# A change to a kernel

A Trainium2 kernel in raw Bass. Each change is traced through the code before it is run; then its result is given, and at the end why.

## The inputs

From the reference program:

~~~python
kernel_name = 'mk_vit_tower_cls_d1_tok_img512_r4_ab0b83'
~~~

The reference program's inputs, by name, type and shape:

~~~text
x: float32 [64, 3, 224, 224]
cls_tok: float32 [1, 1, 128]
L0_tok_conv_w: float32 [768, 128]
L0_tok_conv_b: float32 [128]
L0_tok_cls_token: float32 [1, 1, 128]
L0_tok_pos_embed: float32 [1, 197, 128]
L0_tok_ln1_w: float32 [4, 128]
L0_tok_ln1_b: float32 [4, 128]
L0_tok_qkv_w: float32 [4, 128, 384]
L0_tok_qkv_b: float32 [4, 384]
L0_tok_proj_w: float32 [4, 128, 128]
L0_tok_proj_b: float32 [4, 128]
L0_tok_ln2_w: float32 [4, 128]
L0_tok_ln2_b: float32 [4, 128]
L0_tok_fc1_w: float32 [4, 128, 256]
L0_tok_fc1_b: float32 [4, 256]
L0_tok_fc2_w: float32 [4, 256, 128]
L0_tok_fc2_b: float32 [4, 128]
L0_tok_norm_w: float32 [128]
L0_tok_norm_b: float32 [128]
L0_attn_Wq: float32 [128, 128]
L0_attn_Wk: float32 [128, 128]
L0_attn_Wv: float32 [128, 128]
L0_attn_Wo: float32 [128, 128]
L0_attn_pW1: float32 [64, 1]
L0_attn_pb1: float32 [64]
L0_attn_pW2: float32 [1, 64]
L0_attn_pb2: float32 [1]
L0_ffn_Wq: float32 [128, 1024]
L0_ffn_bq: float32 [1024]
L0_ffn_keys: float32 [8, 2, 64, 64]
L0_ffn_w_down: float32 [4096, 128]
L0_ffn_w_up: float32 [4096, 128]
~~~

## The kernel

This version passes the check below. Parts that the changes do not touch are left out, as marked.

~~~python
from contextlib import ExitStack
import concourse.bass as bass
from concourse import mybir
ALU = mybir.AluOpType
ACT = mybir.ActivationFunctionType
AX = mybir.AxisListType
F32 = mybir.dt.float32
DIM = 128
HEADS = 8
HD = DIM // HEADS
HID = 256
PATCHES = 196
TOK = PATCHES + 1
C = 99
W = 2 * C
# ... lines 16 to 25 left out
class Count:
    made = []
    def __init__(self, sem, per):
        self.sem, self.per = sem, per
        Count.made.append(self)
    def after(self, it, k):
        return it * self.per + (k + 1)
def start(nc):
    with nc.Block() as block:
        @block.gpsimd
        def _(pool):
            for count in Count.made:
                pool.sem_inc(count.sem, 1)
    Count.made.clear()
def build_tower(nc, ctx, B, DEPTH, x_in, base_in, convw_in, layer_in, h, ident):
    NG = B // G
    sb = lambda name, shape: ctx.enter_context(nc.sbuf_tensor(name, shape, F32))
    sem = lambda name: ctx.enter_context(nc.semaphore(name))
    XB = 3
    with ExitStack() as c2:
# ... lines 46 to 75 left out
        def _(dve):
            nc.vector.memset(xbuf[:, :, :, PATCHES:W], 0.0).then_inc(x_pad, 1)
            dve.wait_ge(consts_loaded, 32)
            nc.vector.tensor_tensor(base[:, 0], base[:, 0], base[:, 1], ALU.add).then_inc(base_done, 1)
            dve.wait_ge(base_done, 1)
            for i in range(B):
                dve.wait_ge(emb_done, i + 1)
                nc.vector.tensor_tensor(h[:, i], emb[i % 2][:], base[:, 0], ALU.add).then_inc(emb_taken, 1)
    BF16 = mybir.dt.bfloat16
    NPAIR = 2
    with ExitStack() as c2:
        sb = lambda name, shape, dt=F32: c2.enter_context(nc.sbuf_tensor(name, shape, dt))
# ... lines 88 to 90 left out
        mv = sb("mv", [C, 2, G, 2, 2])
        rstd = sb("rstd", [C, 2, G, 2])
# ... lines 93 to 132 left out
        after = [("next S", j, p) for j in range(EARLY) for p in range(4)]
# ... lines 134 to 141 left out
        SEAT = {"S": 0, "ST": 1}
# ... lines 143 to 153 left out
        filled = sem("filled")
        spare = sem("spare")
        stats_done = [Count(sem(f"stats_done{n}"), 2 * G) for n in range(2)]
        mv_done = [Count(sem(f"mv_done{n}"), 1) for n in range(2)]
        veps_done = [Count(sem(f"veps_done{n}"), 1) for n in range(2)]
        rstd_done = [Count(sem(f"rstd_done{n}"), 1) for n in range(2)]
        z_done = [Count(sem(f"z_done{n}"), G) for n in range(2)]
# ... lines 161 to 174 left out
        def steps(eng, front, rest_of_front=None):
            with eng.Fori(0, DEPTH) as layer:
                eng.wait_ge(wts_loaded, layer * 16 + 16)
                eng.sem_inc(spare, 1)
# ... lines 179 to 185 left out
        def upto(eng, count, it, k):
            eng.wait_ge(count.sem, count.after(it, k))
# ... lines 188 to 264 left out
        def _(pe):
            pe.wait_ge(filled, 6)
# ... lines 267 to 272 left out
            def rows(ps, a, src, col, done):
# ... lines 274 to 298 left out
                mm.then_inc(pair_ready[SEAT["S"]].sem, 1)
# ... lines 300 to 308 left out
            def attend(it, f, par, j, half):
                if half == 0:
                    free(pe, it, "av", j, 0)
                    if j % 2 == 0:
                        ftaken(pe, f, "v", j // 2)
                ps = WK[place[("av", j, 0)][0]]
                seat_taken(pe, it, "ST", j, 2 * half + 1)
                for kc in range(2):
                    keys = C if kc == 0 else TOK - C
                    for g in range(4):
                        hd = 4 * half + g
                        mm = nc.tensor.matmul(ps[32 * g:32 * g + 32, half * W:half * W + W], vaug[0:keys, par, j, kc, hd, :],
                                              probs[0:keys, hd // 2, hd % 2, kc, :], start=(kc == 0), stop=(kc == 1),
                                              skip_group_check=True)
                mm.then_inc(av_half.sem if half == 0 else is_ready("av", j, 0), 1)
            def turn(it, j):
                ps = free(pe, it, "turn", j)
                taken(pe, it, "av", j, 0)
                for qc in range(2):
                    for half in range(2):
                        n = 2 * qc + half
                        mm = nc.tensor.transpose(ps[0:C, n * 128:n * 128 + 128], oraw[:, j % 2, half, qc * C:qc * C + C], ident[:])
                mm.then_inc(is_ready("turn", j), 1)
# ... lines 332 to 397 left out
        def _(act):
            A = nc.scalar
            def front(f, piece):
                if piece == 0:
                    for a in range(G // 2):
                        ps = fready(act, f, "ln1", a)
                        A.activation(flat(yT[:, 0, 2 * a:2 * a + 2, :]), ps[:, 0:2 * W], ACT.Identity,
                                     scale=wts[:, LN1W:LN1W + 1], bias=wts[:, LN1B:LN1B + 1]).then_inc(is_ftaken("ln1", a), 1)
# ... lines 406 to 409 left out
                for t, (name, b) in enumerate((("q", QB), ("k", KB))):
                    ps = fready(act, f, name, a)
                    A.activation(flat(parts[:, t, 0, 2 * a:2 * a + 2, :]), ps[:, 0:2 * W], ACT.Identity,
                                 bias=wts[:, b:b + 1]).then_inc(high_done.sem, 1)
# ... lines 414 to 427 left out
            for it, f, img, next_img, par in steps(act, layer_front, rest_of_front):
                for i in range(G + 1):
                    for p in range(4):
                        if i < G:
# ... lines 432 to 436 left out
                            A.activation(probs[:, p].rearrange("p h k w -> p h (k w)"), ps[:, :, 0:2 * W], ACT.Exp,
                                         scale=float(HD) ** -0.5).then_inc(pair_taken[SEAT["ST"]].sem, 1)
# ... lines 439 to 448 left out
                for a in range(G // 2):
                    ps = ready(act, it, "oT", a)
                    A.copy(flat(oT[:, 2 * a:2 * a + 2, :]), ps[:, 0:2 * W]).then_inc(is_taken("oT", a), 1)
                for a in range(G // 2):
                    ps = ready(act, it, "ln2", a)
                    A.activation(flat(yT[:, 1, 2 * a:2 * a + 2, :]), ps[:, 0:2 * W], ACT.Identity,
                                 scale=wts[:, LN2W:LN2W + 1], bias=wts[:, LN2B:LN2B + 1]).then_inc(is_taken("ln2", a), 1)
                    for hh in range(2):
                        ps = ready(act, it, "f1", a, hh)
                        A.activation(flat(gT[:, a, hh]), ps[:, 0:2 * W], ACT.Gelu,
                                     bias=wts[:, F1B + hh:F1B + hh + 1]).then_inc(is_taken("f1", a, hh), 1)
# ... lines 460 to 462 left out
        def _(dve):
            V = nc.vector
            V.memset(ks[STACK:STACK + PARTS], 1.0).then_inc(filled, 1)
            V.memset(vaug[:, :, :, :, :, 0:HD + 1], 1.0).then_inc(filled, 1)
            V.memset(vaug[:, :, :, :, :, HD + 1:32], 0.0).then_inc(filled, 1)
            V.tensor_copy(identb[:], ident[:]).then_inc(filled, 1)
            def statistics(it, img, n):
                for j in range(G):
                    for c in range(2):
                        V.bn_stats(stats[:, n, j, c, :], h[:, img + j, c, :]).then_inc(stats_done[n].sem, 1)
                upto(dve, stats_done[n], it, 2 * G)
                dve.sem_inc(spare, 1)
                for j in range(G):
                    for c in range(2):
                        agg = V.bn_aggr(mv[:, n, j, c, :], stats[:, n, j, c, :])
                agg.then_inc(mv_done[n].sem, 1)
            def normalise(it, img, n):
                upto(dve, rstd_done[n], it, 1)
                for j in range(G):
                    for c in range(2):
                        zz = V.tensor_scalar(z[:, n, j, c, :], h[:, img + j, c, :], mv[:, n, j, c, 0:1],
                                             rstd[:, n, j, c:c + 1], ALU.subtract, ALU.mult)
                    zz.then_inc(z_done[n].sem, 1)
            def front(f, par, a):
                pair = slice(2 * a, 2 * a + 2)
                for t, (name, b) in enumerate((("q", QB), ("k", KB))):
# ... lines 489 to 498 left out
                    V.tensor_tensor(part(2), rs, part(1), ALU.subtract).then_inc(low_done.sem, 1)
# ... lines 500 to 508 left out
            def layer_front(f, img, par):
                statistics(f, img, 0)
                normalise(f, img, 0)
# ... lines 512 to 515 left out
            def maxima(f, j, pairs=range(4)):
                for p in pairs:
                    ps = seat_ready(dve, f, "S", j, p)
                    V.tensor_reduce(negmax[:, j, :, 2 * p:2 * p + 2].rearrange("p q h -> p h q"),
                                    ps[:, :, 0:2 * W].rearrange("p h (q k) -> p h q k", q=2)[:, :, :, 0:TOK],
                                    axis=AX.X, op=ALU.max, negate=True).then_inc(pair_taken[SEAT["S"]].sem, 1)
# ... lines 522 to 524 left out
            def add_to_h(it, img, name, n, a):
# ... lines 526 to 528 left out
                hp = h[:, bass.ds(img + 2 * a, 2), :, :].rearrange("p i c d -> p (i c d)")
                V.tensor_tensor(hp, hp, ps[0:C, :], ALU.add).then_inc(is_taken(name, a), 1)
            for it, f, img, next_img, par in steps(dve, layer_front, rest_of_front):
                dve.sem_inc(spare, 1)
                for j in range(EARLY, G):
                    maxima(f, j)
                statistics(f + 1, next_img, 0)
                for i in range(G):
                    if i >= 1:
                        taken(dve, it, "turn", i - 1)
                    ps = ready(dve, it, "turn", i)
                    pv = ps[0:C, :].rearrange("p (n e) -> p n e", e=32)
                    V.reciprocal(rsum[:].rearrange("p q h g -> p (q h g)"), pv[:, :, HD]).then_inc(rsum_done.sem, 1)
                    upto(dve, rsum_done, it, i + 1)
                    V.tensor_tensor(o[:, i].rearrange("p q (h e) -> p (q h) e", e=HD), pv[:, :, 0:HD],
                                    rsum[:].rearrange("p q h (g o) -> p (q h g) o", o=1).to_broadcast([C, 2 * HEADS, HD]),
                                    ALU.mult).then_inc(is_taken("turn", i), 1)
                    if i == 0:
                        normalise(f + 1, next_img, 0)
                    if i in (1, 2):
                        front(f + 1, 1 - par, i - 1)
                for a in range(G // 2):
                    add_to_h(it, img, "proj", 0, a)
                taken(dve, it, "proj", G // 2 - 1)
                dve.sem_inc(spare, 1)
                statistics(it, img, 1)
                maxima(f + 1, 0, [0, 1])
                normalise(it, img, 1)
                maxima(f + 1, 0, [2, 3])
                maxima(f + 1, 1)
                for a in range(G // 2):
                    add_to_h(it, img, "f2", 1, a)
                taken(dve, it, "f2", G // 2 - 1)
                dve.sem_inc(spare, 1)
        @block.gpsimd
        def _(pool):
            P = nc.gpsimd
            P.memset(neghalf[:], -0.5).then_inc(filled, 1)
            P.memset(rstd[:], 0.0).then_inc(filled, 1)
            pool.wait_ge(filled, 6)
            def deviations(it, n):
                upto(pool, mv_done[n], it, 1)
                pool.sem_inc(spare, 1)
                P.tensor_scalar(rstd[:, n], mv[:, n, :, :, 1], EPS, None, ALU.add).then_inc(veps_done[n].sem, 1)
                upto(pool, veps_done[n], it, 1)
                P.tensor_tensor(rstd[:, n], rstd[:, n], neghalf[:], ALU.pow).then_inc(rstd_done[n].sem, 1)
            def add_bias(img, n, col):
                pool.sem_inc(spare, 1)
                hp = h[:, bass.ds(img, G), :, :].rearrange("p i c d -> p (i c) d")
                P.tensor_tensor(hp, hp, wts[0:C, col:col + 128].rearrange("p (n d) -> p n d", n=1)
                                .to_broadcast([C, 2 * G, DIM]), ALU.add).then_inc(bias_added[n].sem, 1)
            def split_max(f, j):
                seat_taken(pool, f, "S", j, 3)
                pool.sem_inc(spare, 1)
                m = negmax[:, j]
                for n, op in enumerate((lambda: P.tensor_copy(mparts[:, j, :, 0], m),
                                        lambda: P.tensor_tensor(mrest[:, 0], m, mparts[:, j, :, 0], ALU.subtract),
                                        lambda: P.tensor_copy(mparts[:, j, :, 1], mrest[:, 0]),
                                        lambda: P.tensor_tensor(mrest[:, 1], mrest[:, 0], mparts[:, j, :, 1], ALU.subtract),
# ... lines 588 to 590 left out
                    pool.sem_inc(spare, 1)
            def layer_front(f, img, par):
# ... lines 593 to 598 left out
            for it, f, img, next_img, par in steps(pool, layer_front, rest_of_front):
                upto(pool, z_done[0], f, G)
                add_bias(img, 0, PB)
# ... lines 602 to 605 left out
                upto(pool, z_done[1], it, G)
                add_bias(img, 1, F2B)
                split_max(f + 1, 1)
def build_norm(nc, B, normw_in, cls_in, h):
    with ExitStack() as ctx:
        sb = lambda name, shape: ctx.enter_context(nc.sbuf_tensor(name, shape, F32))
        sem = lambda name: ctx.enter_context(nc.semaphore(name))
        wb = sb("norm_wb", [C, 2, DIM])
        stats = sb("n_stats", [C, G, 2, 6])
        mv = sb("n_mv", [C, G, 2, 2])
        rstd = sb("n_rstd", [C, G, 2])
        neghalf = sb("n_neghalf", [C, G, 2])
        z = sb("n_z", [C, 2, G, 2, DIM])
        loaded, spare, filled, cls_stored = sem("norm_loaded"), sem("n_spare"), sem("n_filled"), sem("cls_stored")
        stats_done = Count(sem("n_stats_done"), 2 * G)
        mv_done = Count(sem("n_mv_done"), 1)
        veps_done = Count(sem("n_veps_done"), 1)
        rstd_done = Count(sem("n_rstd_done"), 1)
        z_done = Count(sem("n_z_done"), 1)
        scaled = Count(sem("n_scaled"), 1)
        shifted = Count(sem("n_shifted"), 1)
        start(nc)
        block = ctx.enter_context(nc.Block())
        @block.sync
        def _(sp):
            sp.dma_start(wb[:], normw_in).then_inc(loaded, 16)
            sp.wait_ge(shifted.sem, shifted.after(B // G, 0))
            sp.dma_start(h[C - 1:C, :, 1, :], cls_in).then_inc(cls_stored, 16)
            sp.wait_ge(cls_stored, 16)
        @block.vector
        def _(dve):
            def statistics(it, img):
                for j in range(G):
                    for c in range(2):
                        nc.vector.bn_stats(stats[:, j, c, :], h[:, img + j, c, :]).then_inc(stats_done.sem, 1)
                dve.wait_ge(stats_done.sem, stats_done.after(it, 2 * G))
                dve.sem_inc(spare, 1)
                for j in range(G):
                    for c in range(2):
                        agg = nc.vector.bn_aggr(mv[:, j, c, :], stats[:, j, c, :])
                agg.then_inc(mv_done.sem, 1)
            dve.wait_ge(loaded, 16)
            statistics(0, 0)
            with dve.Fori(0, B // G) as it:
                dve.wait_ge(rstd_done.sem, rstd_done.after(it, 1))
                for j in range(G):
                    for c in range(2):
                        zz = nc.vector.tensor_scalar(z[:, 0, j, c, :], h[:, it * G + j, c, :], mv[:, j, c, 0:1],
                                                     rstd[:, j, c:c + 1], ALU.subtract, ALU.mult)
                zz.then_inc(z_done.sem, 1)
                statistics(it + 1, (it + 1) % (B // G) * G)
                dve.wait_ge(z_done.sem, z_done.after(it, 1))
                row = lambda n: wb[:, n:n + 1, :].to_broadcast([C, 2 * G, DIM])
                nc.vector.tensor_tensor(z[:, 1].rearrange("p j c d -> p (j c) d"), z[:, 0].rearrange("p j c d -> p (j c) d"),
                                        row(0), ALU.mult).then_inc(scaled.sem, 1)
                dve.wait_ge(scaled.sem, scaled.after(it, 1))
                nc.vector.tensor_tensor(h[:, bass.ds(it * G, G), :, :].rearrange("p j c d -> p (j c) d"),
                                        z[:, 1].rearrange("p j c d -> p (j c) d"), row(1), ALU.add).then_inc(shifted.sem, 1)
                dve.wait_ge(shifted.sem, shifted.after(it, 1))
                dve.sem_inc(spare, 1)
        @block.gpsimd
        def _(pool):
            nc.gpsimd.memset(neghalf[:], -0.5).then_inc(filled, 1)
            pool.wait_ge(filled, 1)
            with pool.Fori(0, B // G + 1) as it:
                pool.wait_ge(mv_done.sem, mv_done.after(it, 1))
                pool.sem_inc(spare, 1)
                nc.gpsimd.tensor_scalar(rstd[:], mv[:, :, :, 1], EPS, None, ALU.add).then_inc(veps_done.sem, 1)
                pool.wait_ge(veps_done.sem, veps_done.after(it, 1))
                nc.gpsimd.tensor_tensor(rstd[:], rstd[:], neghalf[:], ALU.pow).then_inc(rstd_done.sem, 1)
AQ, AK, AV, AO = 0, 128, 256, 384
AMASK = 640
# ... lines 678 to 684 stand in the diff
        wts = sb("a_wts", [128, ANW])
# ... lines 686 to 706 stand in the diff
        ZK = ctx.enter_context(nc.psum_tensor("a_ZK", [128, 512], F32))
# ... lines 708 to 718 stand in the diff
        q_ready = Count(sem("a_q_ready"), 1)
        q_taken = Count(sem("a_q_taken"), 1)
        k_ready = Count(sem("a_k_ready"), 1)
# ... lines 722 to 736 stand in the diff
        added = Count(sem("a_added"), 1)
        start(nc)
        block = ctx.enter_context(nc.Block())
        steps = lambda eng: eng.Fori(0, B // 2)
        def upto(eng, count, n, k):
            eng.wait_ge(count.sem, count.after(n, k))
        @block.sync
        def _(sp):
            sp.dma_start(wts[:], attw_in).then_inc(loaded, 16)
        @block.tensor
        def _(pe):
            def front(n):
                upto(pe, z_done, n, 1)
                upto(pe, k_taken, n, 0)
                for c in range(2):
                    mm = nc.tensor.transpose(z_ps[:, c * C:c * C + C], z[:, c, :], ident[0:C, 0:C])
                mm.then_inc(z_turned.sem, 1)
                upto(pe, zT_done, n, 1)
                upto(pe, v_taken, n, 0)
                nc.tensor.matmul(q_ps, wts[:, AQ:AQ + 128], zT[:], start=True, stop=True).then_inc(q_ready.sem, 1)
# ... lines 757 to 799 stand in the diff
                    for half in range(2):
                        mm = nc.tensor.matmul(PR[:, c * 128:c * 128 + 128], oT[:, half, c * C:c * C + C],
                                              wts[:, AO + 128 * half:AO + 128 * half + 128],
                                              start=(half == 0), stop=(half == 1))
                mm.then_inc(proj_ready.sem, 1)
            pe.wait_ge(loaded, 16)
            for n in range(2):
                front(n)
                values(n)
            with steps(pe) as it:
                for par in range(2):
                    n = it * 2 + par
                    front(n + 2)
                    back(n, par)
# ... lines 814 to 819 stand in the diff
                nc.scalar.copy(zT[:], z_ps).then_inc(zT_done.sem, 1)
                upto(act, q_ready, n, 1)
                for hd in range(HEADS):
                    cp = nc.scalar.activation(qm[:, hd], q_ps, ACT.Identity, scale=wts[:, AMASK + hd:AMASK + hd + 1])
                cp.then_inc(q_taken.sem, 1)
# ... lines 825 to 859 stand in the diff
                    magnitudes(n + 2, par)
                    back(n)
                    values(n + 2, par)
# ... lines 863 to 936 stand in the diff
                    V.tensor_tensor(hp, hp, PR[:, 0:2 * DIM], ALU.add).then_inc(added.sem, 1)
                    upto(dve, added, n, 1)
                    dve.sem_inc(spare, 1)
        @block.gpsimd
# ... lines 941 to 959 stand in the diff
            weigh(0, 0)
            with steps(pool) as it:
# ... lines 962 to 968 stand in the diff
NP = 32
TG = 36
GROUPS = ((0, 32), (32, 64), (64, C))
UNIT = 16
def build_ffn(nc, B, ffnq_in, ffnk_in, ffnb_in, iota_in, wdown_in, wup_in, h, ident):
    BF16 = mybir.dt.bfloat16
    U32 = mybir.dt.uint32
    R = SEG * TK
    units = []
    for g, (t0, t1) in enumerate(GROUPS):
        for t in range(t0, t1, UNIT):
            units.append((g, t, min(t + UNIT, t1)))
    per_group = [sum(1 for u in units if u[0] == g) for g in range(len(GROUPS))]
    with ExitStack() as ctx:
        sb = lambda name, shape, dt=F32: ctx.enter_context(nc.sbuf_tensor(name, shape, dt))
        sem = lambda name: ctx.enter_context(nc.semaphore(name))
        bank = lambda name: ctx.enter_context(nc.psum_tensor(name, [128, 512], F32))
        wd = sb("f_wd", [DIM, NP, 128])
        wu = sb("f_wu", [128, NP, DIM])
        wc = sb("f_wc", [128, 2 * HEADS * FK])
        bc = sb("f_bc", [C, 2 * HEADS * FK])
        iota = sb("f_iota", [128, 128, TG], BF16)
        stats = sb("f_stats", [C, 2, 6])
        mv = sb("f_mv", [C, 2, 2])
        rstd = sb("f_rstd", [C, 2])
        neghalf = sb("f_neghalf", [C, 2])
        z = sb("f_z", [C, 2, DIM])
        zT = sb("f_zT", [128, 2, W])
        sc = sb("f_sc", [C, 2, HEADS, 2, FK])
        top = sb("f_top", [C, SEG, 2, TK])
        topi = sb("f_topi", [C, SEG, 2, TK], U32)
        topf = sb("f_topf", [C, SEG, 2, TK])
        pairs = sb("f_pairs", [C, SEG, TK, TK])
        best = sb("f_best", [C, SEG, TK])
        besti = sb("f_besti", [C, SEG, TK], U32)
        rank = sb("f_rank", [C, 2, SEG, TK], U32)
        rankf = sb("f_rankf", [C, 2, SEG, TK])
        pick = sc[:].rearrange("p c h s k -> p (c h s k)").rearrange("p (d s k a) -> p d s k a", d=2, s=SEG, k=TK)
        got = sb("f_got", [C, 2, SEG, TK])
        goti = sb("f_goti", [C, 3, R], U32)
        gotf = sb("f_gotf", [C, 2, R])
        cols = sb("f_cols", [C, 3, R])
        ex = sb("f_ex", [C, 3, SEG, TK])
        esum = sb("f_esum", [C, 2, SEG])
# ... lines 1013 to 1018 left out
        IN = [bank(f"f_IN{i}") for i in range(2)]
        AA = [bank(f"f_AA{i}") for i in range(2)]
# ... lines 1021 to 1024 left out
        place = {u: (n % 2, n // 2) for n, u in enumerate(uses)}
        work_ready = [Count(sem(f"f_work_ready{b}"), 3) for b in range(2)]
        work_taken = [Count(sem(f"f_work_taken{b}"), 3) for b in range(2)]
        loaded, big_loaded, spare, filled = sem("f_loaded"), sem("f_big_loaded"), sem("f_spare"), sem("f_filled")
# ... lines 1029 to 1031 left out
        mv_done = Count(sem("f_mv_done"), 1)
        veps_done = Count(sem("f_veps_done"), 1)
        rstd_done = Count(sem("f_rstd_done"), 1)
        z_done = Count(sem("f_z_done"), 1)
# ... lines 1036 to 1050 left out
        def upto(eng, count, it, k):
            eng.wait_ge(count.sem, count.after(it, k))
# ... lines 1053 to 1063 left out
        with ExitStack() as c2:
            qt = c2.enter_context(nc.sbuf_tensor("f_qt", [FK, 2 * HEADS, DIM], F32))
            kt = c2.enter_context(nc.sbuf_tensor("f_kt", [FK, 2 * HEADS, FK], F32))
            bt = c2.enter_context(nc.sbuf_tensor("f_bt", [FK, 2 * HEADS, C], F32))
            numbers = c2.enter_context(nc.sbuf_tensor("f_numbers", [128, 128], F32))
            block = c2.enter_context(nc.Block())
# ... lines 1070 to 1091 left out
            def _(dve):
                for n in range(4):
                    dve.wait_ge(comp_ready, n + 1)
                    src = (IN + AA)[n]
                    dst = (wc, bc)[n // 2]
                    rows = (128, C)[n // 2]
                    nc.vector.tensor_copy(dst[:, (n % 2) * 512:(n % 2) * 512 + 512], src[0:rows, :]).then_inc(comp_taken, 1)
                dve.wait_ge(big_loaded, 48)
                nc.vector.tensor_copy(iota[:], numbers[:].rearrange("p (i o) -> p i o", o=1).to_broadcast([128, 128, TG]))
                nc.vector.memset(idx[:], 0.0).then_inc(filled, 1)
                nc.vector.memset(part[:], 0.0).then_inc(filled, 1)
# ... lines 1103 to 1106 left out
        block = ctx.enter_context(nc.Block())
        steps = lambda eng: eng.Fori(0, B // 2)
        @block.tensor
        def _(pe):
            def scores(fr, par):
                ps = free(pe, fr, "z")
                upto(pe, z_done, fr, 1)
                for c in range(2):
                    mm = nc.tensor.transpose(ps[:, c * C:c * C + C], z[:, c, :], ident[0:C, 0:C])
# ... lines 1116 to 1122 left out
            def turn_cols(fr):
                ps = free(pe, fr, "idx")
                upto(pe, cols_done, fr, 1)
                for k in range(3):
                    mm = nc.tensor.transpose(ps[:, k * C:k * C + C], cols[:, k, :], ident[0:C, 0:C])
# ... lines 1128 to 1176 left out
        def _(act):
            def copy_z(fr, par):
                ps = ready(act, fr, "z")
                nc.scalar.copy(zT[:, par, :], ps[:, 0:W]).then_inc(work_taken[place["z"][0]].sem, 1)
# ... lines 1181 to 1185 left out
            with steps(act) as it:
                for par in range(2):
# ... lines 1188 to 1190 left out
                    act.sem_inc(spare, 1)
# ... lines 1192 to 1197 left out
                    nc.scalar.copy(outT[:], OT[:, 0:W]).then_inc(out_taken.sem, 1)
# ... lines 1199 to 1202 left out
        def _(dve):
# ... lines 1204 to 1209 left out
            def met(fr):
                upto(dve, dve_step, fr, n_step[0])
                dve.sem_inc(spare, 1)
# ... lines 1213 to 1215 left out
            def statistics(fr, img):
                for c in range(2):
                    V.bn_stats(stats[:, c, :], h[:, img, c, :]).then_inc(stats_done.sem, 1)
                upto(dve, stats_done, fr, 2)
                dve.sem_inc(spare, 1)
                for c in range(2):
                    agg = V.bn_aggr(mv[:, c, :], stats[:, c, :])
                agg.then_inc(mv_done.sem, 1)
            def normalise(fr, img):
                upto(dve, rstd_done, fr, 1)
                for c in range(2):
                    zz = V.tensor_scalar(z[:, c, :], h[:, img, c, :], mv[:, c, 0:1], rstd[:, c:c + 1], ALU.subtract, ALU.mult)
                zz.then_inc(z_done.sem, 1)
            def copy_scores(fr):
                for k in range(4):
                    c, f = k // 2, k % 2
                    ps = ready(dve, fr, f"s{k}")
                    V.tensor_tensor(sc[:, c, 4 * f:4 * f + 4].rearrange("p h s k -> p (h s k)"), ps[0:C, :],
                                    bc[:, 512 * f:512 * f + 512], ALU.add).then_inc(work_taken[place[f"s{k}"][0]].sem, 1)
            def best_keys(fr):
                taken(dve, fr, "s2")
                taken(dve, fr, "s3")
                dve.sem_inc(spare, 1)
# ... lines 1239 to 1254 left out
            def pair_numbers(fr):
                met(fr)
                V.tensor_tensor(ex[:, 0], best[:], best[:, :, 0:1].to_broadcast([C, SEG, TK]), ALU.subtract).then_inc(diff_done.sem, 1)
# ... lines 1258 to 1273 left out
            def add_up(fr):
                met(fr)
                mark(V.tensor_reduce(got[:].rearrange("p d s k -> p (d s k)"), pick.rearrange("p d s k a -> p (d s k) a"),
                                     axis=AX.X, op=ALU.add))
            def places(fr):
# ... lines 1279 to 1292 left out
                V.scalar_tensor_tensor(cols[:, 0, :], gotf[:, 0, :], float(FK), got[:, 0].rearrange("p s k -> p (s k)"),
                                       ALU.mult, ALU.add).then_inc(cols_done.sem, 1)
# ... lines 1295 to 1330 left out
            dve.wait_ge(filled, 3)
# ... lines 1332 to 1342 left out
            with steps(dve) as it:
                for par in range(2):
# ... lines 1345 to 1369 left out
                    V.tensor_tensor(hp, hp, BK[0:C, 0:2 * DIM], ALU.add).then_inc(added.sem, 1)
                    upto(dve, added, n, 1)
                    dve.sem_inc(spare, 1)
        @block.gpsimd
        def _(pool):
            def deviations(fr):
                upto(pool, mv_done, fr, 1)
                pool.sem_inc(spare, 1)
                nc.gpsimd.tensor_scalar(rstd[:], mv[:, :, 1], EPS, None, ALU.add).then_inc(veps_done.sem, 1)
                upto(pool, veps_done, fr, 1)
                nc.gpsimd.tensor_tensor(rstd[:], rstd[:], neghalf[:], ALU.pow).then_inc(rstd_done.sem, 1)
            def hot_weights(n, g):
                upto(pool, hotc_done[g], n, 1)
                pool.sem_inc(spare, 1)
                t0 = GROUPS[g][0]
                for pt in range(3):
                    nc.gpsimd.tensor_tensor(hotp[:, g % 2, pt], hotc[:, g % 2],
                                            part[:, pt:pt + 1, t0:t0 + TG].to_broadcast([128, NP, TG]),
                                            ALU.mult).then_inc(hotp_done[g].sem, 1)
            nc.gpsimd.memset(neghalf[:], -0.5).then_inc(filled, 1)
            pool.wait_ge(filled, 3)
# ... lines 1391 to 1393 left out
            with steps(pool) as it:
                for par in range(2):
# ... lines 1396 to 1399 left out
                    pool.sem_inc(spare, 1)
                    hot_weights(n, 2)
                    hot_weights(n + 1, 0)
def build(nc, B, DEPTH, x_in, base_in, convw_in, layer_in, ident_in, normw_in, cls_in, attw_in, ffnq_in, ffnk_in, ffnb_in, iota_in, wdown_in, wup_in, out):
    with ExitStack() as ctx:
        h = ctx.enter_context(nc.sbuf_tensor("h", [C, B, 2, DIM], F32))
        ident = ctx.enter_context(nc.sbuf_tensor("ident", [128, 128], F32))
        ident_loaded = ctx.enter_context(nc.semaphore("ident_loaded"))
        with nc.Block() as block:
            @block.sync
            def _(sp):
                sp.dma_start(ident[:], ident_in).then_inc(ident_loaded, 16)
# ... lines 1412 to 1417 left out
        with ExitStack() as c2:
            stored = c2.enter_context(nc.semaphore("stored"))
# ... lines 1420 to 1428 left out
def lay_out(inputs, B):
# ... lines 1430 to 1462 left out
    at = np.zeros((128, ANW), f)
    at[:, AQ:AQ + 128], at[:, AK:AK + 128], at[:, AV:AV + 128] = a("Wq").T, a("Wk").T, a("Wv").T
    for hd in range(HEADS):
        gr, half = hd % 4, hd // 4
# ... lines 1467 to 1479 left out
def kernel(**inputs):
    import concourse.bacc as bacc
    from concourse.bass_utils import run_bass_kernel_spmd
    B = inputs["x"].shape[0]
# ... lines 1484 to 1490 left out
~~~

## The check

Each version is built for the chip and then run in the instruction-level simulator with its race detector on. The run must end, and the outputs must be finite and agree with the reference within bounds. A version can fail by a data race, a semaphore race, a deadlock, NaN or inf, wrong values, a read of memory that it has not written, or a refusal by the build. The simulator fills memory that was never written with NaN and refuses most reads of bytes that still belong to an earlier tile.

## Change 1, to the kernel above

~~~diff
--- before.py
+++ after.py
@@ -678,7 +678,14 @@
 ANW = 648
 TOPK = W // 10
 SEG = 2 * HEADS
+ROWS = HEADS * W
+AT = -(-ROWS // 128)
+AU = -(-AT // 2)
 def build_attention(nc, B, attw_in, h, ident):
+    rows = [min(128, ROWS - 128 * t) for t in range(AT)]
+    tiles_of = [range(2 * u, min(2 * u + 2, AT)) for u in range(AU)]
+    halves = (range(0, (AT + 1) // 2), range((AT + 1) // 2, AT))
+    last_unit = [-(-(W * (hd + 1)) // 256) for hd in range(HEADS)]
     with ExitStack() as ctx:
         sb = lambda name, shape: ctx.enter_context(nc.sbuf_tensor(name, shape, F32))
         sem = lambda name: ctx.enter_context(nc.semaphore(name))
@@ -686,21 +693,23 @@
         stats = sb("a_stats", [C, 2, 6])
         mv = sb("a_mv", [C, 2, 2])
         rstd = sb("a_rstd", [C, 2])
+        nmean = sb("a_nmean", [C, 2])
+        shift = sb("a_shift", [C, 2])
         neghalf = sb("a_neghalf", [C, 2])
         z = sb("a_z", [C, 2, DIM])
         zT = sb("a_zT", [128, W])
         qm = sb("a_qm", [128, HEADS, W])
         kT = sb("a_kT", [128, W])
         v = sb("a_v", [C, 2, 2, 144])
-        mag = sb("a_mag", [C, 2, SEG, W])
-        left = sb("a_left", [C, 2, SEG, W])
-        total = sb("a_total", [C, 2, SEG])
-        top = sb("a_top", [C, SEG, 24])
-        small = sb("a_small", [C, 6, SEG])
-        wgt = sb("a_wgt", [C, SEG, W])
-        wT = sb("a_wT", [C, 2, 2, W])
+        mag = sb("a_mag", [128, 2, AT, W])
+        left = sb("a_left", [128, 2, AT, W])
+        total = sb("a_total", [128, 2, AT])
+        top = sb("a_top", [128, AT, 24])
+        small = sb("a_small", [128, 4, AT])
+        wgt = sb("a_wgt", [128, AT, W])
+        wT = sb("a_wT", [C, 2, ROWS])
         oT = sb("a_oT", [128, 2, W])
-        SC = [ctx.enter_context(nc.psum_tensor(f"a_SC{i}", [C, 512], F32)) for i in range(2)]
+        SC = [ctx.enter_context(nc.psum_tensor(f"a_SC{i}", [128, 512], F32)) for i in range(2)]
         WT = [ctx.enter_context(nc.psum_tensor(f"a_WT{i}", [C, 512], F32)) for i in range(2)]
         OT = ctx.enter_context(nc.psum_tensor("a_OT", [128, 512], F32))
         PR = ctx.enter_context(nc.psum_tensor("a_PR", [C, 512], F32))
@@ -708,11 +717,14 @@
         QV = ctx.enter_context(nc.psum_tensor("a_QV", [128, 512], F32))
         z_ps, k_ps = ZK[:, 0:W], ZK[:, 256:256 + W]
         q_ps, v_ps = QV[:, 0:W], QV[0:C, 256:512]
+        q_rows = qm[:].rearrange("p h w -> p (h w)")
         loaded, spare, filled = sem("a_loaded"), sem("a_spare"), sem("a_filled")
         stats_done = Count(sem("a_stats_done"), 2)
         mv_done = Count(sem("a_mv_done"), 1)
+        nmean_done = Count(sem("a_nmean_done"), 1)
         veps_done = Count(sem("a_veps_done"), 1)
         rstd_done = Count(sem("a_rstd_done"), 1)
+        shift_done = Count(sem("a_shift_done"), 1)
         z_done = Count(sem("a_z_done"), 1)
         z_turned = Count(sem("a_z_turned"), 1)
         zT_done = Count(sem("a_zT_done"), 1)
@@ -722,15 +734,16 @@
         k_taken = Count(sem("a_k_taken"), 1)
         v_ready = Count(sem("a_v_ready"), 1)
         v_taken = Count(sem("a_v_taken"), 1)
-        scores_ready = Count(sem("a_scores_ready"), HEADS)
-        mag_done = Count(sem("a_mag_done"), HEADS)
-        found = Count(sem("a_found"), 3)
-        cleared = Count(sem("a_cleared"), 4)
-        coef_done = Count(sem("a_coef_done"), 7)
+        scores_ready = Count(sem("a_scores_ready"), AU)
+        mag_done = Count(sem("a_mag_done"), AU)
+        found = Count(sem("a_found"), 6)
+        cleared = Count(sem("a_cleared"), 6)
+        blanked = Count(sem("a_blanked"), 1)
+        coef_done = Count(sem("a_coef_done"), 4)
         kept = Count(sem("a_kept"), 1)
         scaled = Count(sem("a_scaled"), 1)
-        wT_ready = Count(sem("a_wT_ready"), HEADS)
-        wT_taken = Count(sem("a_wT_taken"), HEADS)
+        wT_ready = Count(sem("a_wT_ready"), AU)
+        wT_taken = Count(sem("a_wT_taken"), AU)
         av_done = Count(sem("a_av_done"), HEADS)
         oT_taken = Count(sem("a_oT_taken"), 1)
         proj_ready = Count(sem("a_proj_ready"), 1)
@@ -757,43 +770,45 @@
                 nc.tensor.matmul(k_ps, wts[:, AK:AK + 128], zT[:], start=True, stop=True).then_inc(k_ready.sem, 1)
                 upto(pe, q_taken, n, 1)
                 upto(pe, k_taken, n, 1)
-                for hd in range(HEADS):
-                    if hd >= 2:
-                        upto(pe, mag_done, n, hd - 1)
-                    for c in range(2):
-                        mm = nc.tensor.matmul(SC[hd % 2][:, c * W:c * W + W], qm[:, hd, c * C:c * C + C], kT[:],
-                                              start=True, stop=True)
+                for u in range(AU):
+                    if u >= 2:
+                        upto(pe, mag_done, n, u - 1)
+                    for t in tiles_of[u]:
+                        mm = nc.tensor.matmul(SC[u % 2][0:rows[t], t % 2 * W:t % 2 * W + W],
+                                              q_rows[:, 128 * t:128 * t + rows[t]], kT[:], start=True, stop=True)
                     mm.then_inc(scores_ready.sem, 1)
             def values(n):
                 for c in range(2):
                     mm = nc.tensor.matmul(v_ps[:, c * 128:c * 128 + 128], zT[:, c * C:c * C + C], wts[:, AV:AV + 128],
                                           start=True, stop=True)
                 mm.then_inc(v_ready.sem, 1)
-            def turn(n, hd):
-                if hd >= 2:
-                    upto(pe, wT_taken, n, hd - 1)
-                for kc in range(2):
-                    for c in range(2):
-                        mm = nc.tensor.transpose(WT[hd % 2][:, kc * W + c * C:kc * W + c * C + C],
-                                                 wgt[:, c * HEADS + hd, kc * C:kc * C + C], ident[0:C, 0:C])
+            def turn(n, u):
+                if u >= 2:
+                    upto(pe, wT_taken, n, u - 1)
+                for t in tiles_of[u]:
+                    for kc in range(2):
+                        at = (t % 2 * 2 + kc) * 128
+                        mm = nc.tensor.transpose(WT[u % 2][:, at:at + rows[t]], wgt[0:rows[t], t, kc * C:kc * C + C],
+                                                 ident[0:rows[t], 0:rows[t]])
                 mm.then_inc(wT_ready.sem, 1)
             def attend(n, par, hd):
                 g, half = hd % 4, hd // 4
-                upto(pe, wT_taken, n, hd + 1)
+                upto(pe, wT_taken, n, last_unit[hd])
                 for kc in range(2):
                     mm = nc.tensor.matmul(OT[32 * g:32 * g + 32, half * W:half * W + W],
-                                          v[:, par, kc, HD * hd:HD * hd + 32], wT[:, hd % 2, kc, :],
+                                          v[:, par, kc, HD * hd:HD * hd + 32], wT[:, kc, W * hd:W * hd + W],
                                           start=(kc == 0), stop=(kc == 1))
                 mm.then_inc(av_done.sem, 1)
             def back(n, par):
                 upto(pe, scaled, n, 1)
                 upto(pe, v_taken, n, 1)
                 upto(pe, oT_taken, n, 0)
-                turn(n, 0)
-                for hd in range(1, HEADS):
-                    turn(n, hd)
-                    attend(n, par, hd - 1)
-                attend(n, par, HEADS - 1)
+                for u in range(AU + 1):
+                    if u < AU:
+                        turn(n, u)
+                    for hd in range(HEADS):
+                        if last_unit[hd] == u:
+                            attend(n, par, hd)
                 upto(pe, oT_taken, n, 1)
                 upto(pe, added, n, 0)
                 for c in range(2):
@@ -814,6 +829,13 @@
                     values(n + 2)
         @block.scalar
         def _(act):
+            def normalise(n, img):
+                upto(act, shift_done, n, 1)
+                act.sem_inc(spare, 1)
+                for c in range(2):
+                    zz = nc.scalar.activation(z[:, c, :], h[:, img, c, :], ACT.Identity, scale=rstd[:, c:c + 1],
+                                              bias=shift[:, c:c + 1])
+                zz.then_inc(z_done.sem, 1)
             def front(n, par):
                 upto(act, z_turned, n, 1)
                 upto(act, v_ready, n, 0)
@@ -825,35 +847,38 @@
                 upto(act, k_ready, n, 1)
                 nc.scalar.copy(kT[:], k_ps).then_inc(k_taken.sem, 1)
             def magnitudes(n, par):
-                for hd in range(HEADS):
-                    upto(act, scores_ready, n, hd + 1)
-                    for c in range(2):
-                        seg = c * HEADS + hd
-                        ab = nc.scalar.activation(mag[:, par, seg, :], SC[hd % 2][:, c * W:c * W + W], ACT.Abs,
-                                                  accum_out=total[:, par, seg:seg + 1])
+                for u in range(AU):
+                    upto(act, scores_ready, n, u + 1)
+                    for t in tiles_of[u]:
+                        r = rows[t]
+                        ab = nc.scalar.activation(mag[0:r, par, t, :], SC[u % 2][0:r, t % 2 * W:t % 2 * W + W], ACT.Abs,
+                                                  accum_out=total[0:r, par, t:t + 1])
                     ab.then_inc(mag_done.sem, 1)
             def values(n, par):
                 upto(act, v_ready, n, 1)
                 nc.scalar.copy(v[:, par, :, 0:DIM], v_ps.rearrange("p (n d) -> p n d", d=DIM)).then_inc(v_taken.sem, 1)
             def back(n):
-                for hd in range(HEADS):
-                    upto(act, wT_ready, n, hd + 1)
-                    if hd >= 2:
-                        upto(act, av_done, n, hd - 1)
-                    nc.scalar.copy(wT[:, hd % 2].rearrange("p k w -> p (k w)"), WT[hd % 2][:, 0:2 * W]).then_inc(wT_taken.sem, 1)
+                for u in range(AU):
+                    upto(act, wT_ready, n, u + 1)
+                    k, r = len(tiles_of[u]), rows[tiles_of[u][-1]]
+                    nc.scalar.copy(wT[:, :, 256 * u:256 * u + (k - 1) * 128 + r].rearrange("p k (t r) -> p k t r", t=k),
+                                   WT[u % 2][:, 0:256 * k].rearrange("p (t k r) -> p k t r", t=k, k=2)[:, :, :, 0:r]
+                                   ).then_inc(wT_taken.sem, 1)
                 upto(act, av_done, n, HEADS)
                 upto(act, proj_ready, n, 0)
                 act.sem_inc(spare, 1)
                 nc.scalar.copy(oT[:].rearrange("p k w -> p (k w)"), OT[:, 0:2 * W]).then_inc(oT_taken.sem, 1)
             act.wait_ge(loaded, 16)
-            act.wait_ge(filled, 2)
+            act.wait_ge(filled, 6)
             for n in range(2):
+                normalise(n, n)
                 front(n, n)
                 magnitudes(n, n)
                 values(n, n)
             with steps(act) as it:
                 for par in range(2):
                     n = it * 2 + par
+                    normalise(n + 2, (n + 2) % B)
                     front(n + 2, par)
                     upto(act, kept, n, 1)
                     act.sem_inc(spare, 1)
@@ -863,74 +888,73 @@
         @block.vector
         def _(dve):
             V = nc.vector
-            def statistics(n, img):
+            def measure(n, img):
                 for c in range(2):
                     V.bn_stats(stats[:, c, :], h[:, img, c, :]).then_inc(stats_done.sem, 1)
+            def statistics(n):
                 upto(dve, stats_done, n, 2)
+                upto(dve, shift_done, n, 0)
                 dve.sem_inc(spare, 1)
                 for c in range(2):
                     agg = V.bn_aggr(mv[:, c, :], stats[:, c, :])
                 agg.then_inc(mv_done.sem, 1)
-            def normalise(n, img):
-                upto(dve, rstd_done, n, 1)
-                upto(dve, z_turned, n, 0)
-                dve.sem_inc(spare, 1)
-                for c in range(2):
-                    zz = V.tensor_scalar(z[:, c, :], h[:, img, c, :], mv[:, c, 0:1], rstd[:, c:c + 1], ALU.subtract, ALU.mult)
-                zz.then_inc(z_done.sem, 1)
             def find(n, src, r):
-                for s in range(SEG):
-                    mx = V.max(top[:, s, 8 * r:8 * r + 8], src[:, s, :])
-                mx.then_inc(found.sem, 1)
-                upto(dve, found, n, r + 1)
-                if r == 2:
-                    V.memset(top[:, :, TOPK:24], 0.0).then_inc(cleared.sem, 1)
-                    upto(dve, cleared, n, 3)
-                dve.sem_inc(spare, 1)
-            def take_out(n, par, src, r):
-                for s in range(SEG):
-                    mr = V.match_replace(left[:, par, s, :], top[:, s, 8 * r:8 * r + 8], src[:, s, :], 0.0)
-                mr.then_inc(cleared.sem, 1)
-                upto(dve, cleared, n, r + 1 + (r == 2))
-                dve.sem_inc(spare, 1)
-            def coefficients(n, par):
-                upto(dve, scaled, n, 0)
-                for k, step in enumerate((
-                    lambda: V.tensor_reduce(small[:, 0:1, :].rearrange("p o s -> p (o s)"), top[:, :, 0:TOPK], axis=AX.X, op=ALU.add),
-                    lambda: V.tensor_scalar(small[:, 1, :], total[:, par, :], 1e-8, None, ALU.add),
-                    lambda: V.reciprocal(small[:, 2, :], small[:, 1, :]),
-                    lambda: V.tensor_tensor(small[:, 3, :], small[:, 0, :], small[:, 2, :], ALU.mult),
-                    lambda: V.tensor_scalar(small[:, 4, :], small[:, 3, :], 1e-8, None, ALU.add),
-                    lambda: V.reciprocal(small[:, 1, :], small[:, 4, :]),
-                    lambda: V.tensor_tensor(small[:, 5, :], small[:, 1, :], small[:, 2, :], ALU.mult),
-                )):
-                    step().then_inc(coef_done.sem, 1)
-                    upto(dve, coef_done, n, k + 1)
+                for half in range(2):
+                    if r:
+                        upto(dve, cleared, n, 2 * r - 1 + half)
+                    dve.sem_inc(spare, 1)
+                    for t in halves[half]:
+                        mx = V.max(top[0:rows[t], t, 8 * r:8 * r + 8], src[0:rows[t], t, :])
+                    mx.then_inc(found.sem, 1)
+            def take_out(n, par, src, r, tiles, half=None):
+                for t in tiles:
+                    mr = V.match_replace(left[0:rows[t], par, t, :], top[0:rows[t], t, 8 * r:8 * r + 8], src[0:rows[t], t, :], 0.0)
+                if half is not None:
+                    mr.then_inc(cleared.sem, 1)
+            def both_halves(n, par, src, r):
+                for half in range(2):
+                    upto(dve, found, n, 2 * r + 1 + half)
+                    dve.sem_inc(spare, 1)
+                    take_out(n, par, src, r, halves[half], half)
             def pick(n, par, next_img, first=False):
-                upto(dve, mag_done, n, HEADS)
-                dve.sem_inc(spare, 1)
+                upto(dve, mag_done, n, AU)
                 find(n, mag[:, par], 0)
                 if not first:
                     upto(dve, kept, n - 1, 0)
-                    dve.sem_inc(spare, 1)
-                take_out(n, par, mag[:, par], 0)
+                both_halves(n, par, mag[:, par], 0)
                 find(n, left[:, par], 1)
-                take_out(n, par, left[:, par], 1)
+                both_halves(n, par, left[:, par], 1)
                 find(n, left[:, par], 2)
-                statistics(n + 2, next_img)
-                take_out(n, par, left[:, par], 2)
-                coefficients(n, par)
+                measure(n + 2, next_img)
+                upto(dve, found, n, 6)
+                upto(dve, scaled, n, 0)
+                dve.sem_inc(spare, 1)
+                V.memset(top[:, :, TOPK:24], 0.0).then_inc(blanked.sem, 1)
+                V.tensor_reduce(small[:, 0:1, :].rearrange("p o s -> p (o s)"), top[:, :, 0:TOPK], axis=AX.X, op=ALU.add
+                                ).then_inc(coef_done.sem, 1)
+                V.tensor_scalar(small[:, 1, :], total[:, par, :], 1e-8, 1e-8, ALU.add, ALU.mult).then_inc(coef_done.sem, 1)
+                statistics(n + 2)
+                upto(dve, blanked, n, 1)
+                take_out(n, par, left[:, par], 2, halves[0][:3])
+                upto(dve, coef_done, n, 2)
+                V.tensor_tensor(small[:, 2, :], small[:, 0, :], small[:, 1, :], ALU.add).then_inc(coef_done.sem, 1)
+                take_out(n, par, left[:, par], 2, halves[0][3:], 0)
+                upto(dve, coef_done, n, 3)
+                V.reciprocal(small[:, 3, :], small[:, 2, :]).then_inc(coef_done.sem, 1)
+                take_out(n, par, left[:, par], 2, halves[1], 1)
             V.memset(v[:], 0.0).then_inc(filled, 1)
-            dve.wait_ge(filled, 2)
-            statistics(0, 0)
-            normalise(0, 0)
-            statistics(1, 1)
-            normalise(1, 1)
+            V.memset(mag[:, :, AT - 1, :], 0.0).then_inc(filled, 1)
+            V.memset(left[:, :, AT - 1, :], 0.0).then_inc(filled, 1)
+            V.memset(total[:, :, AT - 1:AT], 0.0).then_inc(filled, 1)
+            V.memset(top[:, AT - 1, :], 0.0).then_inc(filled, 1)
+            dve.wait_ge(filled, 6)
+            for n in range(2):
+                measure(n, n)
+                statistics(n)
             pick(0, 0, 2, first=True)
             with steps(dve) as it:
                 for par in range(2):
                     n = it * 2 + par
-                    normalise(n + 2, (n + 2) % B)
                     pick(n + 1, 1 - par, (n + 3) % B)
                     upto(dve, proj_ready, n, 1)
                     hp = h[:, bass.ds(n, 1), :, :].rearrange("p i c d -> p (i c d)")
@@ -941,19 +965,25 @@
         def _(pool):
             def deviations(n):
                 upto(pool, mv_done, n, 1)
+                upto(pool, z_done, n, 0)
                 pool.sem_inc(spare, 1)
+                nc.gpsimd.tensor_scalar(nmean[:], mv[:, :, 0], -1.0, None, ALU.mult).then_inc(nmean_done.sem, 1)
                 nc.gpsimd.tensor_scalar(rstd[:], mv[:, :, 1], EPS, None, ALU.add).then_inc(veps_done.sem, 1)
                 upto(pool, veps_done, n, 1)
                 nc.gpsimd.tensor_tensor(rstd[:], rstd[:], neghalf[:], ALU.pow).then_inc(rstd_done.sem, 1)
+                upto(pool, nmean_done, n, 1)
+                upto(pool, rstd_done, n, 1)
+                nc.gpsimd.tensor_tensor(shift[:], nmean[:], rstd[:], ALU.mult).then_inc(shift_done.sem, 1)
             def weigh(n, par):
-                upto(pool, coef_done, n, 7)
+                upto(pool, coef_done, n, 4)
+                upto(pool, cleared, n, 6)
                 pool.sem_inc(spare, 1)
                 nc.gpsimd.tensor_tensor(wgt[:], mag[:, par], left[:, par], ALU.subtract).then_inc(kept.sem, 1)
                 upto(pool, kept, n, 1)
-                nc.gpsimd.tensor_tensor(wgt[:], wgt[:], small[:, 5:6, :].rearrange("p o s -> p s o").to_broadcast([C, SEG, W]),
+                nc.gpsimd.tensor_tensor(wgt[:], wgt[:], small[:, 3:4, :].rearrange("p o s -> p s o").to_broadcast([128, AT, W]),
                                         ALU.mult).then_inc(scaled.sem, 1)
             nc.gpsimd.memset(neghalf[:], -0.5).then_inc(filled, 1)
-            pool.wait_ge(filled, 2)
+            pool.wait_ge(filled, 6)
             deviations(0)
             deviations(1)
             deviations(2)
@@ -962,7 +992,7 @@
                 for par in range(2):
                     n = it * 2 + par
                     deviations(n + 3)
-                    upto(pool, wT_ready, n, HEADS)
+                    upto(pool, wT_ready, n, AU)
                     weigh(n + 1, 1 - par)
 FK = 64
 TK = 8
~~~

### Trace

1. The diff, hunk by hunk:
- Constants: ROWS, AT, AU, and the lists `rows`, `tiles_of`, `halves`, `last_unit`.
- SBUF: `nmean` and `shift` are new; `mag`, `left`, `total`, `top`, `small`, `wgt`, `wT` change shape. PSUM: SC goes to 128 partitions.
- Semaphores: `nmean_done`, `shift_done`, `blanked` are new; several `per` values change.
- PE: score tiles, `turn` by unit, `attend` from a full `wT`.
- ACT: takes over `normalise`; `magnitudes` and `back` go by unit.
- DVE: `statistics` splits into `measure` and `statistics`; `normalise` leaves; `pick` is reordered; there are four more memsets.
- Pool: `deviations` forms `shift`; `weigh` has new waits.

2. Numbers. ROWS = 8·198 = 1584, AT = 13, AU = 7, `rows[12]` = 48, and `tiles_of[6]` holds tile 12 alone. `halves` are tiles 0–6 and 7–12. `last_unit` is 1, 2, 3, 4, 4, 5, 6, 7. Space: `mag` and `left` each lose 4752 bytes, `wgt` loses 2376 and `wT` gains 9504, so the sum does not grow.

3. PE scores. Unit 0 writes SC[0] columns 0–197 and 198–395; unit 6 writes 48 rows of SC[0]. Does unit 0 of the next image overwrite unit 6 before ACT reads it? `upto(pe, q_taken, n, 1)` follows ACT's `front(n)`, which is queued behind `magnitudes(n-1)`. ScalarE is strict FIFO, so that closes. Inside an image, u = 2 waits for `mag_done` after(n, 1), meaning unit 0 has been read.

4. Transposes. `at` runs over 0, 128, 256, 384 and ends at 512, one bank. The 48-row tile writes columns 0–47 and 128–175. ACT's view `(t k r)` with `[:, :, :, 0:r]` reads exactly those, into `wT` 1536–1583. Row 128t+r is head·198+query, so `wT[:, kc, W*hd:W*hd+W]` is the right head. Head 0 (rows 0–197) waits for unit 1, head 3 (594–791) for four units, head 7 for seven.
The lost `av_done` wait inside ACT's loop guarded a two-slot buffer. Now each unit has its own columns, and the closing `upto(act, av_done, n, HEADS)` protects the next image. In `OT`, each quadrant's kc pair finishes before another start=True in that quadrant, so cleared bits, as the Trainium skill's PSUM page describes them, cost no open sum.

5. Padding rows 48–127 of tile 12. Memsets cover `mag`, `left`, `total` and `top`; five DVE increments and one from Pool make `filled` 6, and ACT, DVE and Pool all wait for 6. There `small[2]` = 0 + 1e-8·1e-8 = 1e-16, its reciprocal is finite, and it multiplies 0. For live rows 1/(S + 1e-8·T) equals the old chain of quotients.

6. Counts in `pick`. `found` gains 2 in each of three rounds, 6 in all. `cleared` gains 2, 2, and then the final take_outs with half=0 and half=1, also 6 (`half is not None` admits 0). Round 1's `find` waits for `cleared` 1 and 2, round 2's for 3 and 4; `both_halves` waits for `found` 1, 2, 3, 4. The blanking memset follows `found` 6, and the last replacement follows `blanked`. `coef_done` gains 4; `weigh` waits for 4 and for `cleared` 6. Reuse of `small` waits for `scaled` of the previous image. All these increments come from one engine per semaphore.

7. The normalise path. Pool's `deviations(n)` waits for `mv_done` and `z_done` after(n, 0), so `rstd` and `shift` are not rewritten before ACT's normalise(n-1) has read them. ACT rewrites `z` after its own `z_turned` wait in the preceding `front`. `bn_aggr` rewrites `mv` after `shift_done` after(n, 0). Is there a cycle? normalise(0) needs shift 0; deviations(1) needs z 0; pick(0)'s statistics(2) needs shift 1; deviations(2) needs mv 2 and z 1, which ACT reaches after magnitudes(0). In trip n, deviations(n+3) needs pick(n+1) and normalise(n+2), which needs only shift n+2 from the previous trip. No cycle appears, the last trip included.

8. The buffer `stats` has only one copy. In `pick`, `measure(n + 2)` rewrites it after the `found` and `cleared` waits. Those belong to instructions queued behind the earlier `bn_aggr`, and VectorE is strict FIFO, so that use is ordered.

9. The opening differs. `for n in range(2): measure(n, n); statistics(n)` queues bn_aggr(0) reading `stats[:, 0]` and `stats[:, 1]`, then directly bn_stats(1) writing `stats[:, 0]` and `stats[:, 1]`. Does a wait lie between them? The `stats_done` and `shift_done` waits for n = 1 are in `statistics(1)`, after both bn_stats have been issued. The `mv_done` increment of bn_aggr(0) is not awaited by DVE. Before the change, `normalise(0, 0)` stood there with `upto(dve, rstd_done, n, 1)`, and `rstd_done` follows `mv_done`, so the removed block took the ordering with it.

10. Does queue order alone close that? The Trainium skill's VectorE page warns that the drain between operations is a start gap and not a data-visibility fence; its measurements there are reads after writes, so for a write after a read it does not say. The kernel offers evidence. In the tower, `taken(dve, it, "turn", i - 1)` makes DVE wait on its own previous multiply before `V.reciprocal` rewrites `rsum`; that multiply only reads `rsum`, so the wait serves a write after a read on one engine. In the norm section each rewrite of `stats` follows a `rstd_done` wait. The suspicion therefore stays open: two accesses to `stats` have only issue order between them, in the prologue, on every run.

11. Other new accesses. `measure` reads image (n+3)%B while the later add writes image n, and the add is followed by a wait for `added`. Wrapped images are read after their own add. ACT's new reads of `h` follow `shift_done`, hence the bn_stats reads of the same image. Pool touches only SBUF. The ACT scale and bias are [C, 1] operands.

12. Weighing: shapes, counts, padding and the cross-engine handshakes close. What remains is the prologue's bn_stats(1) over bn_aggr(0) on `stats`, whose ordering wait left with `normalise`. If the detector accepts queue order for a write after a read, the version should pass; the care around `rsum` suggests that it does not. The forecast is a data race on `stats`, with real doubt.

Verdict before the run: it fails with a data race (chance of passing: 42 in 100).

### Result

The version failed with a data race.

~~~text
RaceCondition: Single-core race (core 0)
WRITE(a_stats) without proper synchronization with prior op READ(a_stats) which is DVE instruction #6622, but this WRITE is only synchronized with DVE instructions through #6621.
Prior Instruction I-5660 : DVE BNStatsAggregate out=[dt.float32@a_mv_set:[[4, 99], [1, 2]]] in=[dt.float32@a_stats_set:[[12, 99], [1, 6]]] 
Current Instruction I-5662 : DVE BNStats out=[dt.float32@a_stats_set:[[12, 99], [1, 6]]] in=[dt.float32@h_set+256:[[16384, 99], [1, 128]]]  update:S[a_stats_done]++1
~~~

## Trying a fix

Step 9 found this fault: READ(a_stats) by I-5660, DVE #6622, is bn_aggr(0), WRITE I-5662 is bn_stats(1), synchronised through #6621 only. The repair makes DVE await `mv_done` of the previous image; only the prologue lacks such an ordering.

~~~diff
--- before.py
+++ after.py
@@ -950,4 +950,5 @@
             dve.wait_ge(filled, 6)
             for n in range(2):
+                upto(dve, mv_done, n, 0)
                 measure(n, n)
                 statistics(n)
~~~

For n = 1 the wait asks `mv_done` for 2: one from `start`, one from the last bn_aggr(0), so both reads of `stats` are over before bn_stats(1). For n = 0 it asks for 1, already given, so no deadlock arises. No space or count changes. In `pick` the `found` waits cover the later rewrites. The remaining risk is a second fault in the reshaped buffers that this early stop hid. Chance of passing: 82 in 100.

The patched version passed the check.

The run confirms that the wait on `mv_done` ends the race on `stats` and that no further fault shows in this check; the patched version was not run on a chip. The patch cures the fault: bn_stats(1) now follows both reads of image 0. It gives up only queueing bn_stats(1) behind unfinished aggregates in the prologue; its wait for n = 0 is already met. The change stays whole.

## Why change 1 failed

Queue order on DVE does not count for the check as synchronization of a write after a read; the message sets this rule. Before the change, `upto(dve, rstd_done, n, 1)` in `normalise(0, 0)` supplied the order, since Pool raises `rstd_done` after waiting for `mv_done`. For the chip, the cases on the Trainium skill's VectorE page are unsynchronized reads after writes, so harm from this write after a read is unclear (not run).

The trace in hindsight. Step 9 decided it, naming `stats`, the pair and the lost `rstd_done` wait. Step 10's doubt, whether queue order suffices, is settled for the checker: it does not. Its support from `taken(dve, it, "turn", i - 1)` leaned on a helper in left-out lines. Step 5's "1/(S + 1e-8·T) equals the old chain" is inexact: both chains give 1/(S + 1e-8·(T + 1e-8)). Its padding value 1e-16 is right. Step 4's "waits for unit 1" for head 0 is off by one in the trace's own numbering: the wait is for one unit, unit 0, which holds rows 0–255. Step 8's account of the later rewrites agrees with the patched version's pass, which has its added wait in the prologue alone.

To carry over. When a block is moved from one engine to another, list the waits it made on the old engine, and check whether a single-copy buffer there is now rewritten after its last read with only queue order between, above all in the prologue.
